# Interleaving of the Vector engine's row-max, softmax-normalise and relative-value pick work in self-attention

A Trainium2 kernel in raw Bass, reviewed for correctness before it was run.

## The reference

~~~python
import numpy as np
import jax
import jax.numpy as jnp
def _softmax(x, axis=-1):
    return jax.nn.softmax(x, axis=axis)
def _gelu(x):
    return jax.nn.gelu(x, approximate=True)
def _silu(x):
    return jax.nn.silu(x)
def _sigmoid(x):
    return jax.nn.sigmoid(x)
def _layernorm(x, axis=-1, eps=1e-05):
    m = jnp.mean(x, axis=axis, keepdims=True)
    v = jnp.var(x, axis=axis, keepdims=True)
    return (x - m) / jnp.sqrt(v + eps)
def _scatter_add(tgt, idx, src, axis=0):
    return tgt.at[idx].add(src)
def _segment_sum(src, seg, n):
    return jax.ops.segment_sum(src, seg, n)
kernel_name = 'mk_decoder_postln_d1_seqx_r4_91d84b'
def setup_inputs(seed: int=0):
    np.random.seed(seed)
    _w = jnp.asarray
    def _rec_inputs():
        import jax
        import jax.numpy as jnp
        _rk = jax.random.key(seed)
        x = -0.0002928 + 1 * jax.random.normal(jax.random.fold_in(_rk, 1), (16, 512, 256), jnp.float32)
        _lenS = 512 - jax.random.randint(jax.random.fold_in(_rk, 7), (16,), 0, max(1, 512 // 4) + 1, jnp.int32)
        _lenS2 = 64 - jax.random.randint(jax.random.fold_in(_rk, 8), (16,), 0, max(1, 64 // 4) + 1, jnp.int32)
        _ctx_1024P = jax.random.normal(jax.random.fold_in(_rk, 11), (16, 16, 256), jnp.float32)
        _ctx_1024c = jax.random.dirichlet(jax.random.fold_in(_rk, 511), 0.3 * jnp.ones((16,), jnp.float32), (16, 64))
        _ctx_1024t = jnp.einsum('bsk,bkd->bsd', _ctx_1024c, _ctx_1024P)
        _ctx_1024t = _ctx_1024t * jax.lax.rsqrt(jnp.mean(jnp.square(_ctx_1024t)) + 1e-12) * 0.953939
        ctx_1024 = -1.39393e-06 + 0.999914 * (_ctx_1024t + 0.3 * jax.random.normal(jax.random.fold_in(_rk, 611), (16, 64, 256), jnp.float32))
        _validS = jnp.arange(512)[None, :] < _lenS[:, None]
        _validS2 = jnp.arange(64)[None, :] < _lenS2[:, None]
        _causal = jnp.tril(jnp.ones((512, 512), dtype=bool))
        mask_1x1xSxS2_ik0 = jnp.where(jnp.broadcast_to(_validS2[0:1, None, None, :], (1, 1, 512, 64)), 0, 1).astype(jnp.int32)
        return (x, ctx_1024, mask_1x1xSxS2_ik0)
    x, ctx_1024, mask_1x1xSxS2_ik0 = _rec_inputs()
    def _L0_attn_setup():
        import jax, jax.numpy as jnp
        import numpy as np
        NUM_HEADS = 16
        MAX_REL = 128
        def _rel_embeds(table, q_len, k_len):
            dist = jnp.arange(q_len)[:, None] - jnp.arange(k_len)[None, :]
            idx = jnp.clip(dist, -MAX_REL, MAX_REL) + MAX_REL
            return table[idx]
        key = jax.random.key(seed)
        ks = jax.random.split(key, 11)
        B, T, E = (4, 256, 256)
        D = E // NUM_HEADS
        P = 2 * MAX_REL + 1
        s = 0.02
        return {'hidden_states': jax.random.normal(ks[0], (B, T, E), jnp.float32), 'Wq': jax.random.normal(ks[1], (E, E), jnp.float32) * s, 'bq': jax.random.normal(ks[2], (E,), jnp.float32) * s, 'Wk': jax.random.normal(ks[3], (E, E), jnp.float32) * s, 'bk': jax.random.normal(ks[4], (E,), jnp.float32) * s, 'Wv': jax.random.normal(ks[5], (E, E), jnp.float32) * s, 'bv': jax.random.normal(ks[6], (E,), jnp.float32) * s, 'Wo': jax.random.normal(ks[7], (E, E), jnp.float32) * s, 'bo': jax.random.normal(ks[8], (E,), jnp.float32) * s, 'rel_k_emb': jax.random.normal(ks[9], (P, D), jnp.float32) * s, 'rel_v_emb': jax.random.normal(ks[10], (P, D), jnp.float32) * s}
    _L0_attn_all = _L0_attn_setup()
    _L0_attn_in = {k: v for k, v in _L0_attn_all.items() if k in ('Wq', 'bq', 'Wk', 'bk', 'Wv', 'bv', 'Wo', 'bo', 'rel_k_emb', 'rel_v_emb')}
    del _L0_attn_all
    def _L0_xattn_setup():
        import jax, jax.numpy as jnp
        import numpy as np
        B, S, D, H = (2, 512, 256, 16)
        DK = D // H
        key = jax.random.key(seed)
        ks = jax.random.split(key, 12)
        sc = 1.0 / np.sqrt(D)
        inp = {'q': jax.random.normal(ks[0], (B, S, D), jnp.float32), 'k': jax.random.normal(ks[1], (B, S, D), jnp.float32), 'v': jax.random.normal(ks[2], (B, S, D), jnp.float32), 'mask': jnp.tril(jnp.ones((S, S), jnp.int32))[None, None], 'Wq': jax.random.normal(ks[3], (D, D), jnp.float32) * sc, 'bq': jax.random.normal(ks[4], (D,), jnp.float32) * 0.02, 'Wk': jax.random.normal(ks[5], (D, D), jnp.float32) * sc, 'bk': jax.random.normal(ks[6], (D,), jnp.float32) * 0.02, 'Wv': jax.random.normal(ks[7], (D, D), jnp.float32) * sc, 'bv': jax.random.normal(ks[8], (D,), jnp.float32) * 0.02, 'Wo': jax.random.normal(ks[9], (D, D), jnp.float32) * sc, 'bo': jax.random.normal(ks[10], (D,), jnp.float32) * 0.02}
        return inp
    _L0_xattn_all = _L0_xattn_setup()
    _L0_xattn_in = {k: v for k, v in _L0_xattn_all.items() if k in ('Wq', 'bq', 'Wk', 'bk', 'Wv', 'bv', 'Wo', 'bo')}
    del _L0_xattn_all
    def _L0_ffn_setup():
        import jax, jax.numpy as jnp
        import numpy as np
        B, S, H, I = (2, 512, 256, 128)
        E, K, G, TG = (64, 8, 8, 4)
        SCALE = 2.5
        CAP = 256
        key = jax.random.key(seed)
        ks = jax.random.split(key, 6)
        hidden_states = jax.random.normal(ks[0], (B, S, H), jnp.float32)
        gate_w = jax.random.normal(ks[1], (E, H), jnp.float32) * 0.02
        gate_bias = jax.random.normal(ks[2], (E,), jnp.float32) * 0.02
        w_gate = jax.random.normal(ks[3], (E, H, I), jnp.float32) * (1.0 / np.sqrt(H))
        w_up = jax.random.normal(ks[4], (E, H, I), jnp.float32) * (1.0 / np.sqrt(H))
        w_down = jax.random.normal(ks[5], (E, I, H), jnp.float32) * (1.0 / np.sqrt(I))
        return {'hidden_states': hidden_states, 'gate_w': gate_w, 'gate_bias': gate_bias, 'w_gate': w_gate, 'w_up': w_up, 'w_down': w_down}
    _L0_ffn_all = _L0_ffn_setup()
    _L0_ffn_in = {k: v for k, v in _L0_ffn_all.items() if k in ('gate_w', 'gate_bias', 'w_gate', 'w_up', 'w_down')}
    del _L0_ffn_all
    return {'x': x, 'ctx_1024': ctx_1024, 'mask_1x1xSxS2_ik0': mask_1x1xSxS2_ik0, 'L0_attn_Wq': _L0_attn_in['Wq'], 'L0_attn_bq': _L0_attn_in['bq'], 'L0_attn_Wk': _L0_attn_in['Wk'], 'L0_attn_bk': _L0_attn_in['bk'], 'L0_attn_Wv': _L0_attn_in['Wv'], 'L0_attn_bv': _L0_attn_in['bv'], 'L0_attn_Wo': _L0_attn_in['Wo'], 'L0_attn_bo': _L0_attn_in['bo'], 'L0_attn_rel_k_emb': _L0_attn_in['rel_k_emb'], 'L0_attn_rel_v_emb': _L0_attn_in['rel_v_emb'], 'L0_xattn_Wq': _L0_xattn_in['Wq'], 'L0_xattn_bq': _L0_xattn_in['bq'], 'L0_xattn_Wk': _L0_xattn_in['Wk'], 'L0_xattn_bk': _L0_xattn_in['bk'], 'L0_xattn_Wv': _L0_xattn_in['Wv'], 'L0_xattn_bv': _L0_xattn_in['bv'], 'L0_xattn_Wo': _L0_xattn_in['Wo'], 'L0_xattn_bo': _L0_xattn_in['bo'], 'L0_ffn_gate_w': _L0_ffn_in['gate_w'], 'L0_ffn_gate_bias': _L0_ffn_in['gate_bias'], 'L0_ffn_w_gate': _L0_ffn_in['w_gate'], 'L0_ffn_w_up': _L0_ffn_in['w_up'], 'L0_ffn_w_down': _L0_ffn_in['w_down']}
def reference(x, ctx_1024, mask_1x1xSxS2_ik0, L0_attn_Wq, L0_attn_bq, L0_attn_Wk, L0_attn_bk, L0_attn_Wv, L0_attn_bv, L0_attn_Wo, L0_attn_bo, L0_attn_rel_k_emb, L0_attn_rel_v_emb, L0_xattn_Wq, L0_xattn_bq, L0_xattn_Wk, L0_xattn_bk, L0_xattn_Wv, L0_xattn_bv, L0_xattn_Wo, L0_xattn_bo, L0_ffn_gate_w, L0_ffn_gate_bias, L0_ffn_w_gate, L0_ffn_w_up, L0_ffn_w_down):
    import jax
    import jax.numpy as jnp
    def _L0_attn_ref(hidden_states, Wq, bq, Wk, bk, Wv, bv, Wo, bo, rel_k_emb, rel_v_emb):
        import jax, jax.numpy as jnp
        import numpy as np
        NUM_HEADS = 16
        MAX_REL = 128
        def _rel_embeds(table, q_len, k_len):
            dist = jnp.arange(q_len)[:, None] - jnp.arange(k_len)[None, :]
            idx = jnp.clip(dist, -MAX_REL, MAX_REL) + MAX_REL
            return table[idx]
        B, T, E = hidden_states.shape
        H = NUM_HEADS
        D = E // H
        scaling = jnp.sqrt(jnp.asarray(D, hidden_states.dtype))
        q = hidden_states @ Wq.T + bq
        k = hidden_states @ Wk.T + bk
        v = hidden_states @ Wv.T + bv
        qh = q.reshape(B, T, H, D).transpose(0, 2, 1, 3)
        kh = k.reshape(B, T, H, D).transpose(0, 2, 1, 3)
        vh = v.reshape(B, T, H, D).transpose(0, 2, 1, 3)
        score1 = jnp.einsum('bhqd,bhkd->bhqk', qh, kh)
        rel_k = _rel_embeds(rel_k_emb, T, T)
        s2 = jnp.einsum('bhqd,qkd->qbhk', qh, rel_k)
        s2 = s2.reshape(T, H, B, T).transpose(2, 1, 0, 3)
        scores = (score1 + s2) / scaling
        attn = jax.nn.softmax(scores, axis=-1)
        w1 = jnp.einsum('bhqk,bhkd->bhqd', attn, vh)
        rel_v = _rel_embeds(rel_v_emb, T, T)
        se = attn.reshape(B * H, T, T).transpose(1, 0, 2)
        w2 = jnp.einsum('qnk,qkd->qnd', se, rel_v)
        w2 = w2.reshape(T, H, B, D).transpose(2, 1, 0, 3)
        out = (w1 + w2).transpose(0, 2, 1, 3).reshape(B, T, E)
        return out @ Wo.T + bo
    def _L0_xattn_ref(q, k, v, mask, Wq, bq, Wk, bk, Wv, bv, Wo, bo):
        import jax, jax.numpy as jnp
        import numpy as np
        B, S, D, H = (2, 512, 256, 16)
        DK = D // H
        b, s, _ = q.shape
        qh = (q @ Wq.T + bq).reshape(b, s, H, DK).transpose(0, 2, 1, 3)
        kh = (k @ Wk.T + bk).reshape(b, -1, H, DK).transpose(0, 2, 1, 3)
        vh = (v @ Wv.T + bv).reshape(b, -1, H, DK).transpose(0, 2, 1, 3)
        scores = jnp.einsum('bhqd,bhkd->bhqk', qh, kh) / np.sqrt(DK)
        scores = jnp.where(mask == 0, jnp.float32(-1000000000.0), scores)
        attn = jax.nn.softmax(scores, axis=-1)
        x = jnp.einsum('bhqk,bhkd->bhqd', attn, vh)
        x = x.transpose(0, 2, 1, 3).reshape(b, s, H * DK)
        return x @ Wo.T + bo
    def _L0_ffn_ref(hidden_states, gate_w, gate_bias, w_gate, w_up, w_down):
        import jax, jax.numpy as jnp
        import numpy as np
        B, S, H, I = (2, 512, 256, 128)
        E, K, G, TG = (64, 8, 8, 4)
        SCALE = 2.5
        CAP = 256
        b, s, h = hidden_states.shape
        x = hidden_states.reshape(-1, h)
        n = x.shape[0]
        logits = x.astype(jnp.float32) @ gate_w.astype(jnp.float32).T
        scores = jax.nn.sigmoid(logits)
        sfc = scores + gate_bias[None, :]
        group_scores = jax.lax.top_k(sfc.reshape(n, G, E // G), 2)[0].sum(-1)
        gidx = jax.lax.top_k(group_scores, TG)[1]
        gmask = jnp.zeros((n, G), bool).at[jnp.arange(n)[:, None], gidx].set(True)
        smask = jnp.repeat(gmask, E // G, axis=1)
        tmp = jnp.where(smask, sfc, -jnp.inf)
        topk_idx = jax.lax.top_k(tmp, K)[1]
        topk_w = jnp.take_along_axis(scores, topk_idx, axis=1)
        topk_w = topk_w / (topk_w.sum(-1, keepdims=True) + 1e-20)
        topk_w = topk_w * SCALE
        e = topk_idx.reshape(-1)
        token = jnp.repeat(jnp.arange(n), K)
        oh = jax.nn.one_hot(e, E, dtype=jnp.int32)
        pos = jnp.take_along_axis(jnp.cumsum(oh, 0) - 1, e[:, None], 1)[:, 0]
        valid = pos < CAP
        pos_c = jnp.where(valid, pos, CAP)
        buf = jnp.zeros((E, CAP + 1, h), x.dtype).at[e, pos_c].set(x[token])[:, :CAP]
        g = jnp.einsum('ech,ehi->eci', buf, w_gate)
        u = jnp.einsum('ech,ehi->eci', buf, w_up)
        y = jnp.einsum('eci,eih->ech', jax.nn.silu(g) * u, w_down)
        y_slots = y[e, jnp.minimum(pos, CAP - 1)]
        w_slot = topk_w.reshape(-1) * valid.astype(topk_w.dtype)
        out = jnp.zeros((n, h), jnp.float32).at[token].add(y_slots * w_slot[:, None])
        return out.reshape(b, s, h)
    x = _layernorm(x + _L0_attn_ref(x, L0_attn_Wq, L0_attn_bq, L0_attn_Wk, L0_attn_bk, L0_attn_Wv, L0_attn_bv, L0_attn_Wo, L0_attn_bo, L0_attn_rel_k_emb, L0_attn_rel_v_emb), axis=-1)
    x = _layernorm(x + _L0_xattn_ref(x, ctx_1024, ctx_1024, mask_1x1xSxS2_ik0, L0_xattn_Wq, L0_xattn_bq, L0_xattn_Wk, L0_xattn_bk, L0_xattn_Wv, L0_xattn_bv, L0_xattn_Wo, L0_xattn_bo), axis=-1)
    x = _layernorm(x + _L0_ffn_ref(x, L0_ffn_gate_w, L0_ffn_gate_bias, L0_ffn_w_gate, L0_ffn_w_up, L0_ffn_w_down), axis=-1)
    return x
_drawn_inputs = setup_inputs
def setup_inputs(seed=0):
    import zlib
    import numpy as np
    out = dict(_drawn_inputs(seed))
    spreads = {}
    factors = {'L0_attn_Wq': 5.675,
     'L0_attn_bq': 8.0,
     'L0_attn_Wk': 5.67,
     'L0_attn_bk': 8.0,
     'L0_attn_rel_k_emb': 8.0,
     'L0_attn_rel_v_emb': 2.675,
     'L0_xattn_bk': 8.0}
    for name, (base, spread) in spreads.items():
        noise = np.random.default_rng([zlib.crc32(name.encode()), seed]).standard_normal(out[name].shape)
        drawn = base * np.exp(spread * noise) if base else spread * noise
        out[name] = jnp.asarray(drawn.astype(out[name].dtype))
    for name, factor in factors.items():
        out[name] = (out[name] * factor).astype(out[name].dtype)
    return out
~~~

## The kernel before

This version passed the check below.

Parts that the change does not touch are left out, as marked.

~~~python
from contextlib import ExitStack
import numpy as np
import concourse.bass as bass
from concourse import mybir
from concourse.alu_op_type import AluOpType as ALU
ACT = mybir.ActivationFunctionType
F32 = mybir.dt.float32
I32 = mybir.dt.int32
U32 = mybir.dt.uint32
AX_X = mybir.AxisListType.X
P = 128
B, S, E = 16, 512, 256
H, D = 16, 16
MAXREL = 128
HALVES = E // P
QG = P // H
NG = S // QG
GT = P // QG
KT = S // P
TKW = 2 * S - QG
TVZ = 3 * P
SC = D ** -0.5
QT = S // P
SK = 64
TOK = B * S
NT = TOK // P
NX = 64
GE = 8
TOP_GROUPS = 4
CAP = 256
SLOT_A = SLOT_B = 16
SLOT_BITS = 4
ROUTE_SCALE = 2.5
NEG = -1e9
FAR = 1e30
TAKEN = -3e38
UNCHOSEN = 65536.0
EPS = 1e-5
HH = H // HALVES
NORM_STEPS = 3
CTX_STEPS = HALVES + B // 4
# ... lines 42 to 54 left out
def project_queries(nc, d, qs, far_scores):
    with ExitStack() as ctx:
        def sb(name, shape):
            return ctx.enter_context(nc.sbuf_tensor(name, shape, F32))
# ... lines 59 to 63 left out
        psQ = [ctx.enter_context(nc.psum_tensor(f"psQ{i}", [P, HALVES, S], F32)) for i in range(2)]
        psF = [ctx.enter_context(nc.psum_tensor(f"psF{i}", [H, S], F32)) for i in range(2)]
        w_in, projected, kept, far_ready, far_kept = (
            ctx.enter_context(nc.semaphore(n)) for n in ("wq_in", "q_projected", "q_kept", "far_ready", "far_kept"))
        x_in = [ctx.enter_context(nc.semaphore(f"xq_in{i}")) for i in range(2)]
        stored = [ctx.enter_context(nc.semaphore(f"q_stored{i}")) for i in range(2)]
        far_stored = [ctx.enter_context(nc.semaphore(f"far_stored{i}")) for i in range(2)]
# ... lines 71 to 117 left out
        def _(act):
            for b in range(B):
# ... lines 120 to 122 left out
                if b >= 2:
                    act.wait_ge(far_stored[b % 2], 16 * (b // 2))
                nc.scalar.activation(far[b % 2][:], psF[b % 2][:].rearrange("h (g j) -> h j g", j=QG), ACT.Copy).then_inc(far_kept, 1)
                act.wait_ge(far_kept, b + 1)
                act.dma_start(far_scores[b], far[b % 2][:]).then_inc(far_stored[b % 2], 16)
# ... lines 128 to 130 left out
def self_attention(nc, d, qs, far_scores, attnT, rel):
    with ExitStack() as ctx:
        def sb(name, shape, dt=F32):
            return ctx.enter_context(nc.sbuf_tensor(name, shape, dt))
        def ps(name, shape):
            return ctx.enter_context(nc.psum_tensor(name, shape, F32))
        def sem(name):
            return ctx.enter_context(nc.semaphore(name))
        HP = P // HALVES
# ... lines 140 to 187 left out
        max_ready = sem("max_ready")
        exp_ready = sem("exp_ready")
        norm_step = sem("norm_step")
        weights_ready = sem("weights_ready")
        transposed = sem("transposed")
        probsT_ready = sem("probsT_ready")
# ... lines 194 to 211 left out
        N_CONST = 16 * len(loads)
        projections = [("k", 0), ("k", 1)] + [("v", t) for t in range(KT)]
        KEYS, VALUES = slice(0, HALVES), slice(HALVES, None)
        HALF = len(projections) // 2
        REL_STORES = HALVES * QG * 16
        def near_tiles(tile):
            return [t for t in range(KT) if abs(t - tile) <= 1]
        def near_far(tile):
            near = near_tiles(tile)
            first, end = near[0] * P, (near[-1] + 1) * P
            return slice(first, end), (slice(end, S) if first == 0 else slice(0, first))
        def is_first(b):
            return isinstance(b, int) and b == 0
        block = ctx.enter_context(nc.Block())
        @block.sync
        def _(sp):
# ... lines 228 to 236 left out
            def load_qrep(b, half):
                head = qs[:, bass.ds(b * D, D), half * (S // 2):(half + 1) * (S // 2)].rearrange("h e s -> e h s")
                for j in range(QG):
                    sp.dma_start(qrep[half][j * D:(j + 1) * D, :, :], head).then_inc(qrep_in[half], 16)
            def load_far_scores(b):
                for a in range(HALVES):
                    for j in range(QG):
                        rows = slice((a * QG + j) * HH, (a * QG + j + 1) * HH)
                        sp.dma_start(far_in[rows, bass.ds(b % 2 * NG, NG)],
                                     far_scores[a * HH:(a + 1) * HH, bass.ds(b, 1), j, :].rearrange("h b g -> (h b) g"))\
                            .then_inc(far_scores_in, 16)
            def store_values(b, tile):
                sp.wait_ge(values_kept, b * KT + tile + 1)
# ... lines 250 to 252 left out
            def store_rel(b):
# ... lines 254 to 256 left out
                for a in range(HALVES):
                    for j in range(QG):
                        rows = slice((a * QG + j) * HH, (a * QG + j + 1) * HH)
                        dst = rel[a * HH:(a + 1) * HH, j::QG, bass.ds(b * D, D)]
                        sp.dma_start(dst, rel_out[rows, bass.ds(b % 2 * NG, NG), :]).then_inc(rel_stored, 16)
            def batch(b, more=True):
                if not is_first(b):
                    store_rel(b - 1)
                if more:
                    sp.wait_ge(projected, (b + 1) * len(projections))
                    load_x(b + 1)
                if not is_first(b):
                    sp.wait_ge(qdiag_ready, b * NG)
                    sp.wait_ge(max_ready, b * NG)
                if more:
                    load_q(b + 1)
                    load_far_scores(b + 1)
                if not is_first(b):
                    load_qrep(b, 1)
                    store_values(b - 1, KT - 1)
                store_values(b, 0)
                if more:
                    sp.wait_ge(qdiag_ready, b * NG + NG // 2)
                    load_qrep(b + 1, 0)
# ... lines 281 to 288 left out
            with sp.Fori(1, B - 1) as b:
                batch(b)
            batch(B - 1, more=False)
            store_values(B - 1, KT - 1)
            store_rel(B - 1)
# ... lines 294 to 297 left out
        def _(pool):
# ... lines 299 to 301 left out
            def build(b, i, n, half, first=False):
                if not first:
                    pool.wait_ge(scores_ready, b * NG + i - 1)
                for a in range(HALVES):
                    nc.gpsimd.tensor_tensor(
                        qdiag[n][:, a, :, :],
                        qT[:, bass.ds(b % 2 * HALVES + a, 1), bass.ds(i * QG, QG)].rearrange("p a q -> p (a q)").unsqueeze(2).to_broadcast([P, QG, HH]),
                        head_mask[:].unsqueeze(1).to_broadcast([P, QG, HH]), ALU.mult)
                nc.gpsimd.tensor_tensor(
                    qdiag[n][:, HALVES:, :, :],
                    qrep[half][:, :, bass.ds((i - half * (NG // 2)) * QG, QG)].rearrange("p (a h) j -> p a j h", a=HALVES),
                    query_mask[:].unsqueeze(1).unsqueeze(3).to_broadcast([P, HALVES, QG, HH]), ALU.mult)\
                    .then_inc(qdiag_ready, 1)
            def batch(b):
                pool.wait_ge(q_in, b * 16 + 16)
                for half in range(2):
                    pool.wait_ge(qrep_in[half], (b + 1) * 16 * QG)
                    i = half * (NG // 2)
                    build(b, i, 0, half, first=is_first(b) and half == 0)
                    build(b, i + 1, 1, half, first=is_first(b) and half == 0)
                    with pool.Fori(half * (NG // 4) + 1, (half + 1) * (NG // 4)) as t:
                        build(b, t * 2, 0, half)
# ... lines 324 to 328 left out
        def _(pe):
            pe.wait_ge(consts_in, N_CONST)
            pe.wait_ge(ones_set, 2)
            def project(b, part):
                pe.wait_ge(x_in, b * 16 + 16)
                for n, (kind, m) in list(enumerate(projections))[part]:
                    if n >= 2:
                        pe.wait_ge(kept_act if n % 2 else kept_dve, b * HALF + n // 2)
                    if n % 2 and not is_first(b):
                        pe.wait_ge(values_kept, b * KT - (kind == "k"))
                    dst = psP[n % 2]
                    for a in range(HALVES):
                        if kind == "v":
                            nc.tensor.matmul(dst[:, 0:E], xT[:, a, m * P:(m + 1) * P], wv[:, a, :],
                                             start=a == 0, stop=False)
                        else:
                            mm = nc.tensor.matmul(dst[:], wk[:, a, m * P:(m + 1) * P], xT[:, a, :], start=a == 0, stop=a == HALVES - 1)
                    if kind == "v":
# ... lines 347 to 351 left out
            def scores(b, i, n, tile, first=False):
                pe.wait_ge(qdiag_ready, b * NG + i + 1)
                if not first:
                    pe.wait_ge(exp_ready, b * NG + i - 1)
                for a in range(HALVES):
                    nc.tensor.matmul(psS[n][a * HP:(a + 1) * HP, :], qdiag[n][:, a, :, :].rearrange("p j h -> p (j h)"),
                                     kT[:, a, :], start=True, stop=False)
                near, _ = near_far(tile)
                nc.tensor.matmul(psS[n][:, near], qdiag[n][:, HALVES:, :, :].rearrange("p a j h -> p (a j h)"),
                                 relk[:, bass.ds(S - QG - i * QG + near.start, near.stop - near.start)],
                                 start=False, stop=True).then_inc(scores_ready, 1)
            def transpose(b, i, n):
                pe.wait_ge(weights_ready, b * NG + i + 1)
                for t in range(KT):
                    mm = nc.tensor.transpose(psT[n][:, t, :], probs[n][:, t * P:(t + 1) * P], ident[:])
                mm.then_inc(transposed, 1)
            def rel_part(b, i, n, tile):
                pe.wait_ge(probsT_ready, b * NG + i + 1)
                if not (is_first(b) and isinstance(i, int) and i < 2):
                    pe.wait_ge(rel_read, b * NG + i - 1)
                near = near_tiles(tile)
                for t in near:
                    weights = probsT[tile % 2][:, t, i % GT, :]
                    mm = nc.tensor.matmul(psR[n][:, 0:P], weights, relv[:, bass.ds((i * QG + (1 - t) * P) * D, P)],
                                          start=t == near[0], stop=t == near[-1])
                mm.then_inc(rel_ready, 1)
            def values(b, tile):
                if tile == 0:
                    pe.wait_ge(kept_dve, b * HALF + HALF)
                    pe.wait_ge(kept_act, b * HALF + HALF)
                if not (is_first(b) and tile == 0):
                    pe.wait_ge(values_kept, b * KT + tile)
                for c in range(H // 4):
# ... lines 385 to 393 left out
                mm.then_inc(values_ready, 1)
            def batch(b, more=True):
                for i in range(3, NG):
                    scores(b, i, i % 2, i // GT)
                    transpose(b, i - 2, i % 2)
                    rel_part(b, i - 3, (i - 3) % 2, (i - 3) // GT)
                    if i == 3:
                        project(b, VALUES)
                    if i > GT and i % GT == 2:
                        values(b, i // GT - 1)
                    if more and i == NG - GT + 5:
                        project(b + 1, KEYS)
                transpose(b, NG - 2, 0)
                rel_part(b, NG - 3, 1, KT - 1)
                if more:
                    keys_kept(b + 1)
                    scores(b + 1, 0, 0, 0)
                if more:
                    scores(b + 1, 1, 1, 0)
                transpose(b, NG - 1, 1)
                rel_part(b, NG - 2, 0, KT - 1)
                if more:
                    scores(b + 1, 2, 0, 0)
                    transpose(b + 1, 0, 0)
# ... lines 418 to 426 left out
            with pe.Fori(1, B - 1) as b:
                batch(b)
            batch(B - 1, more=False)
        @block.scalar
        def _(act):
            act.wait_ge(consts_in, N_CONST)
            def project(b, part):
                for n, (kind, m) in list(enumerate(projections))[part]:
# ... lines 435 to 437 left out
                    if kind == "v":
                        mm = nc.scalar.activation(v[:, m, 0:E], psP[1][:, 0:E], ACT.Copy)
                    else:
                        mm = nc.scalar.activation(kT[:, m, :], psP[1][:],
                                                  ACT.Identity, bias=bk[:, m:m + 1])
                    mm.then_inc(kept_act, 1)
            def exp(b, i, n, tile):
                act.wait_ge(max_ready, b * NG + i + 1)
                for side, keys in enumerate(near_far(tile)):
                    mm = nc.scalar.activation(
                        probs[n][:, keys], psS[n][:, keys], ACT.Exp, bias=negmax[n][:, side:side + 1],
                        accum_out=sums[:, bass.ds(b % 2 * NG + i, 1), side:side + 1].rearrange("p g i -> p (g i)"))
                mm.then_inc(exp_ready, 1)
            def keep(b, i, n, tile):
                act.wait_ge(transposed, b * NG + i + 1)
                if isinstance(i, int) and i % GT == 0 and not (is_first(b) and tile < 2):
                    act.wait_ge(values_ready, b * KT + tile - 1)
                nc.scalar.activation(probsT[tile % 2][:, :, bass.ds(i - tile * GT, 1), :].rearrange("p t g r -> p t (g r)"),
                                     psT[n][:], ACT.Copy).then_inc(probsT_ready, 1)
            def keep_values(b, tile):
                act.wait_ge(values_ready, b * KT + tile + 1)
                if not (is_first(b) and tile < 2):
                    act.wait_ge(values_stored[tile % 2], (b * KT // 2 + tile // 2) * 4 * 16)
                nc.scalar.activation(values_out[tile % 2][:], psV, ACT.Copy).then_inc(values_kept, 1)
            def step(b, i, n, tile=None):
                keep(b, i - 2, n, (i - 2) // GT if tile is None else tile)
                exp(b, i, n, i // GT if tile is None else tile)
            def batch(b, more=True):
                step(b, 3, 1)
                if not is_first(b):
                    keep_values(b - 1, KT - 1)
                project(b, VALUES)
                for tile in range(KT):
                    if tile:
                        for i in range(tile * GT, tile * GT + 4):
                            step(b, i, i % 2)
                        keep_values(b, tile - 1)
                    with act.Fori(tile * GT // 2 + 2, (tile + 1) * GT // 2) as t:
                        step(b, t * 2, 0, tile)
                        step(b, t * 2 + 1, 1, tile)
                if more:
                    act.wait_ge(scores_ready, (b + 1) * NG)
                    project(b + 1, KEYS)
                keep(b, NG - 2, 0, KT - 1)
                if more:
                    exp(b + 1, 0, 0, 0)
                keep(b, NG - 1, 1, KT - 1)
                if more:
                    exp(b + 1, 1, 1, 0)
                    keep(b + 1, 0, 0, 0)
                    exp(b + 1, 2, 0, 0)
            project(0, KEYS)
            exp(0, 0, 0, 0)
            exp(0, 1, 1, 0)
            keep(0, 0, 0, 0)
            exp(0, 2, 0, 0)
            batch(0)
            with act.Fori(1, B - 1) as b:
                batch(b)
            batch(B - 1, more=False)
            keep_values(B - 1, KT - 1)
        @block.vector
        def _(dve):
            dve.wait_ge(consts_in, N_CONST)
            def project(b, part):
                for n, (kind, m) in list(enumerate(projections))[part]:
                    if n % 2:
                        continue
                    dve.wait_ge(projected, b * len(projections) + n + 1)
                    if kind == "v":
                        mm = nc.vector.tensor_copy(v[:, m, 0:E], psP[0][:, 0:E])
                    else:
                        mm = nc.vector.tensor_scalar(kT[:, m, :], psP[0][:],
                                                     bk[:, m:m + 1], None, ALU.add)
                    mm.then_inc(kept_dve, 1)
            def far_scores_arrived(b):
                dve.wait_ge(far_scores_in, (b + 1) * 16 * HALVES * QG)
            def rowmax(b, i, n, tile):
                dve.wait_ge(scores_ready, b * NG + i + 1)
                for side, keys in enumerate(near_far(tile)):
                    last = nc.vector.tensor_reduce(part_max[n][:, side:side + 1], psS[n][:, keys], AX_X, ALU.max, negate=True)
                last.then_inc(part_max_ready, 1)
                dve.wait_ge(part_max_ready, b * NG + i + 1)
                near, beyond = part_max[n][:, 0:1], part_max[n][:, 1:2]
                far_score = far_in[:, bass.ds(b % 2 * NG + i, 1)]
                nc.vector.tensor_scalar(negmax[n][:, 0:1], beyond, far_score, near, ALU.subtract, ALU.min)
                nc.vector.tensor_scalar(negmax[n][:, 1:2], near, far_score, beyond, ALU.add, ALU.min).then_inc(max_ready, 1)
            def normalise(b, i, n):
                g = b * NG + i
                at = b % 2 * NG + i
                dve.wait_ge(exp_ready, g + 1)
                nc.vector.tensor_reduce(total[n][:], sums[:, bass.ds(at, 1), :].rearrange("p g i -> p (g i)"), AX_X, ALU.add).then_inc(norm_step, 1)
                dve.wait_ge(norm_step, 2 * g + 1)
                nc.vector.reciprocal(inv[:, bass.ds(at, 1)], total[n][:]).then_inc(norm_step, 1)
                dve.wait_ge(norm_step, 2 * g + 2)
                nc.vector.tensor_scalar(probs[n][:], probs[n][:], inv[:, bass.ds(at, 1)], None, ALU.mult).then_inc(weights_ready, 1)
            def pick(b, i, n):
                dve.wait_ge(rel_ready, b * NG + i + 1)
                nc.vector.tensor_tensor(picked[n][:], psR[n][:, 0:P], out_mask[:], ALU.mult).then_inc(rel_read, 1)
                dve.wait_ge(rel_read, b * NG + i + 1)
                nc.vector.tensor_reduce(rel_out[:, bass.ds(b % 2 * NG + i, 1), :].rearrange("p g e -> p (g e)"),
                                        picked[n][:].rearrange("p (j e) -> p e j", e=D), AX_X, ALU.add).then_inc(reduced, 1)
            def finish(b):
                chain = Chain(dve, finish_step, 2, b)
                groups = bass.ds(b % 2 * NG, NG)
                dve.wait_ge(reduced, b * NG + NG)
                half = NG // 2
                chain.link(nc.vector.tensor_tensor(far[:], sums[:, groups, 1], inv[:, groups], ALU.mult))
                for side in range(2):
                    last = nc.vector.tensor_tensor(
                        far_out[:, side * half:(side + 1) * half, :], far[:, side * half:(side + 1) * half].unsqueeze(2).to_broadcast([P, half, D]),
                        relv_far[:, side, :].unsqueeze(1).to_broadcast([P, half, D]), ALU.mult)
                chain.link(last)
                nc.vector.tensor_tensor(rel_out[:, groups, :], rel_out[:, groups, :], far_out[:], ALU.add).then_inc(finished, 1)
                chain.end()
            def step(b, i, n, tile=None):
                rowmax(b, i, n, i // GT if tile is None else tile)
                normalise(b, i - 1, 1 - n)
                if not (isinstance(i, int) and i < 4):
                    pick(b, i - 4, n)
            def batch(b, more=True):
                if not is_first(b):
                    dve.wait_ge(rel_free, b)
                step(b, 3, 1)
                project(b, VALUES)
                for tile in range(KT):
                    if tile:
                        for i in range(tile * GT, tile * GT + 4):
                            step(b, i, i % 2)
                    with dve.Fori(tile * GT // 2 + 2, (tile + 1) * GT // 2) as t:
                        step(b, t * 2, 0, tile)
                        step(b, t * 2 + 1, 1, tile)
                if more:
                    dve.wait_ge(scores_ready, (b + 1) * NG)
                    project(b + 1, KEYS)
                    far_scores_arrived(b + 1)
                    rowmax(b + 1, 0, 0, 0)
                normalise(b, NG - 1, 1)
                pick(b, NG - 4, 0)
                if more:
                    rowmax(b + 1, 1, 1, 0)
                    normalise(b + 1, 0, 0)
                pick(b, NG - 3, 1)
                if more:
                    rowmax(b + 1, 2, 0, 0)
                    normalise(b + 1, 1, 1)
                pick(b, NG - 2, 0)
                pick(b, NG - 1, 1)
                finish(b)
            project(0, KEYS)
            far_scores_arrived(0)
            rowmax(0, 0, 0, 0)
            rowmax(0, 1, 1, 0)
            normalise(0, 0, 0)
            rowmax(0, 2, 0, 0)
            normalise(0, 1, 1)
            batch(0)
            with dve.Fori(1, B - 1) as b:
                batch(b)
            batch(B - 1, more=False)
def take_moments(nc, r, stats, moments, engine, step, base, moments_ready):
    for t in range(QT):
        last = nc.vector.bn_stats(stats[:, t, :], r[:, t, :])
    last.then_inc(step, 1)
    engine.wait_ge(step, base + 1)
    engine.sem_inc(step, 1)
    for t in range(QT):
        last = nc.vector.bn_aggr(moments[:, t, :], stats[:, t, :])
    last.then_inc(moments_ready, 1)
def deviation(nc, act, turn, moments, rstd, eps, moments_ready, deviation_ready):
    act.wait_ge(moments_ready, turn + 1)
    nc.scalar.activation(rstd[:], moments[:, :, 1], ACT.Sqrt, bias=eps[:]).then_inc(deviation_ready, 1)
def apply_norm(nc, r, out, moments, rstd, engine, step, base, turn, deviation_ready):
    engine.wait_ge(deviation_ready, turn + 1)
    nc.vector.reciprocal(rstd[:], rstd[:]).then_inc(step, 1)
    engine.wait_ge(step, base + 3)
    for t in range(QT):
        last = nc.vector.tensor_scalar(out[:, t, :], r[:, t, :], moments[:, t, 0:1], rstd[:, t:t + 1],
                                       ALU.subtract, ALU.mult)
    return last
def cross_attention(nc, d, attnT, rel, x2_rows, acc_rows, gate_scores):
    with ExitStack() as ctx:
        def sb(name, shape, dt=F32):
            return ctx.enter_context(nc.sbuf_tensor("x_" + name, shape, dt))
        def ps(name, shape):
            return ctx.enter_context(nc.psum_tensor("x_" + name, shape, F32))
        def sem(name):
            return ctx.enter_context(nc.semaphore("x_" + name))
        PAIRS = H // 2
        wo, wq, wk, wv, wo2 = (sb(n, [P, HALVES, E]) for n in ("wo", "wq", "wk", "wv", "wo2"))
        wg = sb("wg", [P, HALVES, NX])
        bo, bo2 = sb("bo", [P, E]), sb("bo2", [P, E])
        bv, ones = sb("bv", [1, E]), sb("ones", [1, P])
        bq, bqs, bk = (sb(n, [P, HALVES]) for n in ("bq", "bqs", "bk"))
        ident = sb("ident", [P, P])
        half_mask = sb("half_mask", [P, HH])
        pair_mask = sb("pair_mask", [P, 2 * D])
        mask_in = sb("mask_in", [P, QT, SK], I32)
        keep = sb("keep", [P, QT, SK])
        fill = sb("fill", [P, QT, SK])
        ctxT = sb("ctxT", [P, HALVES, B // 2, 2, SK])
# ... lines 639 to 649 left out
        prT = sb("prT", [P, PAIRS, QT, P])
        negmax, inv = (sb(n, [P, QT, H]) for n in ("negmax", "inv"))
        stats1, stats2 = sb("stats1", [P, QT, 6]), sb("stats2", [P, QT, 6])
        moments1, moments2 = sb("moments1", [P, QT, 2]), sb("moments2", [P, QT, 2])
# ... lines 654 to 683 left out
        shifted = sem("shifted")
        exp_ready = sem("exp_ready")
        weights_ready = sem("weights_ready")
        x1_ready = sem("x1_ready")
        x2_ready = sem("x2_ready")
# ... lines 689 to 706 left out
        N_W = 16 * len(weights)
        class Uses:
            def __init__(self, first, turn):
                self.first, self.turn = first, turn
            def at(self, b, name, x, z):
                if b is None:
                    return self.first.index(name)
                names = [n for n in self.turn if (x or n[0] != "x") and (z or n[0] != "z")]
                n = names.index(name) + len(self.first)
                if isinstance(b, int) and b == 0:
                    return n
                return b * len(self.turn) + n - sum(m[0] == "z" for m in self.turn)
# ... lines 719 to 771 left out
        def _(pool):
# ... lines 773 to 784 left out
            def diag_k(b):
                for a in range(HALVES):
                    mm = nc.gpsimd.tensor_tensor(
                        kdiag[:, a, :, :], kT[:, a, bass.ds(b, 1), :].to_broadcast([P, HH, SK]),
                        half_mask[:].unsqueeze(2).to_broadcast([P, HH, SK]), ALU.mult)
                mm.then_inc(kdiag_ready, 1)
            def diag_v(b):
                nc.gpsimd.tensor_tensor(
                    vdiag[:], v[:, bass.ds(b, 1), :].rearrange("p b (g c) -> p (b g) c", c=2 * D),
                    pair_mask[:].unsqueeze(1).to_broadcast([P, PAIRS, 2 * D]), ALU.mult).then_inc(vdiag_ready, 1)
            def tiles(b, t0):
                for t in (t0, t0 + 1):
# ... lines 797 to 825 left out
        def _(pe):
# ... lines 827 to 895 left out
            def transpose_weights(b, t, at):
                pe.wait_ge(weights_ready, b * QT + t + 1)
                for c in range(2):
                    bank = take("T", at, c)
# ... lines 900 to 912 left out
            def turn(b, x=True, z=True):
# ... lines 914 to 917 left out
                pe.wait_ge(kdiag_ready, b + 1)
                in_sbuf(usesT.at(None, "x_q", True, True) if isinstance(b, int) and b == 0
                        else atT("x_a" if x else "w0") - 1)
                scores(b, 0)
# ... lines 922 to 961 left out
        def _(act):
# ... lines 963 to 969 left out
            def queries(at):
                act.wait_ge(bankT_full, 2 * at + 1)
                nc.scalar.activation(qT[:, 0, :], flat(bankT[0]), ACT.Identity, bias=bqs[:, 0:1], scale=SC).then_inc(bankT_empty[0], 1)
            def exp(b, t):
                act.wait_ge(shifted, b * QT + t + 1)
                nc.scalar.activation(pr[t % 2][:], sc[t % 2][:], ACT.Exp).then_inc(exp_ready, 1)
            def keep_weights(t, at):
                for c in range(2):
                    act.wait_ge(bankT_full, 2 * at + c + 1)
                    nc.scalar.activation(prT[:, 4 * c:4 * c + 4, t, :], bankT[c][:], ACT.Copy).then_inc(bankT_empty[c], 1)
            def gate(at):
                for i in range(2):
                    act.wait_ge(bankR_full, 2 * at + i + 1)
                    nc.scalar.activation(eneg[:, 2 * i:2 * i + 2, :], bankR[i][:, :, 0:NX], ACT.Exp, scale=-1.0).then_inc(bankR_empty[i], 1)
            def turn(b, x=True, z=True):
                def atT(name):
# ... lines 986 to 1018 left out
        def _(dve):
# ... lines 1020 to 1025 left out
            nc.vector.tensor_scalar(keep[:], mask_in[:], 0, None, ALU.not_equal)
            nc.vector.tensor_scalar(fill[:], mask_in[:], 0, NEG, ALU.is_equal, ALU.mult).then_inc(mask_ready, 1)
            n = 0
            for half in range(2):
# ... lines 1030 to 1051 left out
            def queries(at):
                dve.wait_ge(bankT_full, 2 * at + 2)
                nc.vector.tensor_scalar(qT[:, 1, :], flat(bankT[1]), bq[:, 1:2], SC, ALU.add, ALU.mult).then_inc(bankT_empty[1], 1)
            def residual(at, x, r):
                for i in range(2):
# ... lines 1057 to 1073 left out
            def take_scores(b, t):
                dve.wait_ge(bankS_full, b * QT + t + 1)
                nc.vector.tensor_tensor(sc[t % 2][:], bankS[t % 2][:], keep[:, t, :].unsqueeze(1).to_broadcast([P, H, SK]),
                                        ALU.mult).then_inc(bankS_empty, 1)
            def rowmax(b, t):
                dve.wait_ge(filled, b * QT + t + 1)
                nc.vector.tensor_reduce(negmax[:, t, :], sc[t % 2][:], AX_X, ALU.max, negate=True).then_inc(max_ready, 1)
            def divide(b, t):
                step = b * 2 * QT + 2 * t
                dve.wait_ge(exp_ready, b * QT + t + 1)
                nc.vector.tensor_reduce(inv[:, t, :], pr[t % 2][:], AX_X, ALU.add).then_inc(soft_step, 1)
                dve.wait_ge(soft_step, step + 1)
                nc.vector.reciprocal(inv[:, t, :], inv[:, t, :]).then_inc(soft_step, 1)
                dve.wait_ge(soft_step, step + 2)
                nc.vector.tensor_tensor(pr[t % 2][:], pr[t % 2][:], inv[:, t, :].unsqueeze(2).to_broadcast([P, H, SK]),
                                        ALU.mult).then_inc(weights_ready, 1)
            def gate(b, at):
                for i in range(2):
                    dve.wait_ge(bankR_empty[i], at + 2)
                nc.vector.tensor_scalar(eneg[:], eneg[:], 1.0, None, ALU.add).then_inc(gate_step, 1)
                dve.wait_ge(gate_step, 2 * b + 1)
                nc.vector.reciprocal(gate_scores[:, bass.ds(b * QT, QT), :], eneg[:]).then_inc(gate_step, 1)
            def turn(b, x=True, z=True):
                def atT(name):
# ... lines 1098 to 1141 left out
def route(nc, d, gate_scores, slot_token, slot_weight, slot_index, slot_scale):
    with ExitStack() as ctx:
        def sb(name, shape, dt=F32):
            return ctx.enter_context(nc.sbuf_tensor("r_" + name, shape, dt))
        def sem(name):
            return ctx.enter_context(nc.semaphore("r_" + name))
        G = NX // GE
        CH = 512 // NX
# ... lines 1150 to 1175 left out
        banks = [ctx.enter_context(nc.psum_tensor(f"r_bank{i}", [P, 512], F32)) for i in range(8)]
# ... lines 1177 to 1194 left out
        NCHUNK = NT // CH
# ... lines 1196 to 1236 left out
        def _(pool):
# ... lines 1238 to 1240 left out
            for g in range(G):
                for c in range(NCHUNK):
                    pool.wait_ge(onehot_ready, n + 1)
                    s = second[n % 2]
                    nc.gpsimd.tensor_tensor(
                        s[:, 1].rearrange("p t e b -> p t (e b)"), s[:, 0].rearrange("p t e b -> p t (e b)"),
                        token1[:, c * CH:(c + 1) * CH].unsqueeze(2).to_broadcast([P, CH, GE * SLOT_B]),
                        ALU.mult).then_inc(token_ready, 1)
                    n += 1
        @block.vector
        def _(dve):
# ... lines 1252 to 1320 left out
            for g in range(G):
                e = slice(g * GE, (g + 1) * GE)
                for c in range(NCHUNK):
# ... lines 1324 to 1331 left out
                    dve.wait_ge(onehot_ready, n + 1)
                    v.tensor_tensor(s[:, 2], s[:, 0], gate_scores[:, t, e].unsqueeze(3).to_broadcast(shape), ALU.mult).then_inc(second_ready, 1)
                    n += 1
                dve.wait_ge(chunk_done, n)
# ... lines 1336 to 1348 left out
def experts(nc, d, x2_rows, acc_rows, slot_index, slot_scale):
    with ExitStack() as ctx:
        def sb(name, shape, dt=F32):
            return ctx.enter_context(nc.sbuf_tensor("e_" + name, shape, dt))
        def sem(name):
            return ctx.enter_context(nc.semaphore("e_" + name))
        NS = 4
# ... lines 1356 to 1363 left out
        bankT, bankH, bankY = ([ctx.enter_context(nc.psum_tensor(f"e_{n}{i}", [P, 2, CAP], F32)) for i in range(2)]
# ... lines 1365 to 1386 left out
        def _(pool):
# ... lines 1388 to 1406 left out
            AHEAD = 3
# ... lines 1408 to 1482 left out
        def _(dve):
            def product(e, s, first=False):
                dve.wait_ge(silu_ready, e + 1)
                if not first:
                    dve.wait_ge(down_done, e - 1)
                nc.vector.tensor_tensor(hidden[s % 2][:], silu[s % 2][:], bankH[s % 2][:, 1, :], ALU.mult).then_inc(hidden_ready, 1)
            def scale(e, t, s, first=False):
                dve.wait_ge(down_done, e + 1)
                if not first:
# ... lines 1492 to 1506 left out
def final_norm(nc, acc_rows, out):
    with ExitStack() as ctx:
        def sb(name, shape, dt=F32):
            return ctx.enter_context(nc.sbuf_tensor("f_" + name, shape, dt))
        def sem(name):
            return ctx.enter_context(nc.semaphore("f_" + name))
# ... lines 1513 to 1626 left out
def program(nc, d, out):
    qs = nc.dram_tensor("q_scratch", [B, E, S], F32).ap()
    far_scores = nc.dram_tensor("far_scores_scratch", [B, H, QG, NG], F32).ap()
    attnT = nc.dram_tensor("attn_scratch", [B, E, S], F32).ap()
    rel = nc.dram_tensor("rel_scratch", [B, S, E], F32).ap()
    x2_rows = nc.dram_tensor("x2_scratch", [TOK + CAP, E], F32).ap()
    acc_rows = [nc.dram_tensor(f"acc_scratch{i}", [TOK + CAP, E], F32).ap() for i in range(2)]
    slot_token = nc.dram_tensor("slot_token_scratch", [NX * CAP], F32).ap()
    slot_weight = nc.dram_tensor("slot_weight_scratch", [NX * CAP], F32).ap()
    project_queries(nc, d, qs, far_scores)
    self_attention(nc, d, qs, far_scores, attnT, rel)
    with (nc.sbuf_tensor("gate_scores", [P, NT, NX], F32) as gate_scores,
          nc.sbuf_tensor("slot_index", [P, 2 * NX], U32) as slot_index,
          nc.sbuf_tensor("slot_scale", [P, 2 * NX], F32) as slot_scale):
# ... lines 1641 to 1645 left out
def kernel(**inputs):
# ... lines 1647 to 1651 left out
    d = {k: nc.dram_tensor(f"in_{k}", v.shape, mybir.dt.from_np(v.dtype), kind="ExternalInput").ap()
         for k, v in arrays.items()}
    out = nc.dram_tensor("out", [B, S, E], F32, kind="ExternalOutput").ap()
# ... lines 1655 to 1658 left out
~~~

## The change

In each self-attention step the Vector engine ran three short dependent chains one after another, waiting inside each chain for its own previous instruction. The change splits the chains into stages (`maxima`, `exponents_bias`, `add_sums`, `invert`, `scale`, `pick`, `collect`). A new `work` function issues the stages of the three groups alternately, so one chain's latency is covered by the others' instructions. The prologue, steady loop and batch boundary all use `work`, with `None` for a group that has no part. The arithmetic and semaphore totals are meant to stay the same.

~~~diff
--- before.py
+++ after.py
@@ -509,35 +509,51 @@
                     else:
                         mm = nc.vector.tensor_scalar(kT[:, m, :], psP[0][:],
                                                      bk[:, m:m + 1], None, ALU.add)
                     mm.then_inc(kept_dve, 1)
-            def far_scores_arrived(b):
-                dve.wait_ge(far_scores_in, (b + 1) * 16 * HALVES * QG)
-            def rowmax(b, i, n, tile):
+            def maxima(b, i, n, tile):
                 dve.wait_ge(scores_ready, b * NG + i + 1)
                 for side, keys in enumerate(near_far(tile)):
                     last = nc.vector.tensor_reduce(part_max[n][:, side:side + 1], psS[n][:, keys], AX_X, ALU.max, negate=True)
                 last.then_inc(part_max_ready, 1)
+            def exponents_bias(b, i, n):
                 dve.wait_ge(part_max_ready, b * NG + i + 1)
                 near, beyond = part_max[n][:, 0:1], part_max[n][:, 1:2]
                 far_score = far_in[:, bass.ds(b % 2 * NG + i, 1)]
                 nc.vector.tensor_scalar(negmax[n][:, 0:1], beyond, far_score, near, ALU.subtract, ALU.min)
                 nc.vector.tensor_scalar(negmax[n][:, 1:2], near, far_score, beyond, ALU.add, ALU.min).then_inc(max_ready, 1)
-            def normalise(b, i, n):
-                g = b * NG + i
-                at = b % 2 * NG + i
-                dve.wait_ge(exp_ready, g + 1)
-                nc.vector.tensor_reduce(total[n][:], sums[:, bass.ds(at, 1), :].rearrange("p g i -> p (g i)"), AX_X, ALU.add).then_inc(norm_step, 1)
-                dve.wait_ge(norm_step, 2 * g + 1)
-                nc.vector.reciprocal(inv[:, bass.ds(at, 1)], total[n][:]).then_inc(norm_step, 1)
-                dve.wait_ge(norm_step, 2 * g + 2)
-                nc.vector.tensor_scalar(probs[n][:], probs[n][:], inv[:, bass.ds(at, 1)], None, ALU.mult).then_inc(weights_ready, 1)
+            def add_sums(b, i, n):
+                dve.wait_ge(exp_ready, b * NG + i + 1)
+                nc.vector.tensor_reduce(total[n][:], sums[:, bass.ds(b % 2 * NG + i, 1), :].rearrange("p g i -> p (g i)"), AX_X, ALU.add)\
+                    .then_inc(norm_step, 1)
+            def invert(b, i, n):
+                dve.wait_ge(norm_step, 2 * (b * NG + i) + 1)
+                nc.vector.reciprocal(inv[:, bass.ds(b % 2 * NG + i, 1)], total[n][:]).then_inc(norm_step, 1)
+            def scale(b, i, n):
+                dve.wait_ge(norm_step, 2 * (b * NG + i) + 2)
+                nc.vector.tensor_scalar(probs[n][:], probs[n][:], inv[:, bass.ds(b % 2 * NG + i, 1)], None, ALU.mult).then_inc(weights_ready, 1)
             def pick(b, i, n):
                 dve.wait_ge(rel_ready, b * NG + i + 1)
                 nc.vector.tensor_tensor(picked[n][:], psR[n][:, 0:P], out_mask[:], ALU.mult).then_inc(rel_read, 1)
+            def collect(b, i, n):
                 dve.wait_ge(rel_read, b * NG + i + 1)
                 nc.vector.tensor_reduce(rel_out[:, bass.ds(b % 2 * NG + i, 1), :].rearrange("p g e -> p (g e)"),
                                         picked[n][:].rearrange("p (j e) -> p e j", e=D), AX_X, ALU.add).then_inc(reduced, 1)
+            def work(n, tile, maxima_of, scale_of, pick_of):
+                if maxima_of:
+                    maxima(*maxima_of, n, tile)
+                if scale_of:
+                    add_sums(*scale_of, 1 - n)
+                if pick_of:
+                    pick(*pick_of, n)
+                if maxima_of:
+                    exponents_bias(*maxima_of, n)
+                if scale_of:
+                    invert(*scale_of, 1 - n)
+                if pick_of:
+                    collect(*pick_of, n)
+                if scale_of:
+                    scale(*scale_of, 1 - n)
             def finish(b):
                 chain = Chain(dve, finish_step, 2, b)
                 groups = bass.ds(b % 2 * NG, NG)
                 dve.wait_ge(reduced, b * NG + NG)
@@ -550,12 +566,10 @@
                 chain.link(last)
                 nc.vector.tensor_tensor(rel_out[:, groups, :], rel_out[:, groups, :], far_out[:], ALU.add).then_inc(finished, 1)
                 chain.end()
             def step(b, i, n, tile=None):
-                rowmax(b, i, n, i // GT if tile is None else tile)
-                normalise(b, i - 1, 1 - n)
-                if not (isinstance(i, int) and i < 4):
-                    pick(b, i - 4, n)
+                work(n, i // GT if tile is None else tile, (b, i), (b, i - 1),
+                     None if isinstance(i, int) and i < 4 else (b, i - 4))
             def batch(b, more=True):
                 if not is_first(b):
                     dve.wait_ge(rel_free, b)
                 step(b, 3, 1)
@@ -569,29 +583,20 @@
                         step(b, t * 2 + 1, 1, tile)
                 if more:
                     dve.wait_ge(scores_ready, (b + 1) * NG)
                     project(b + 1, KEYS)
-                    far_scores_arrived(b + 1)
-                    rowmax(b + 1, 0, 0, 0)
-                normalise(b, NG - 1, 1)
-                pick(b, NG - 4, 0)
-                if more:
-                    rowmax(b + 1, 1, 1, 0)
-                    normalise(b + 1, 0, 0)
-                pick(b, NG - 3, 1)
-                if more:
-                    rowmax(b + 1, 2, 0, 0)
-                    normalise(b + 1, 1, 1)
-                pick(b, NG - 2, 0)
-                pick(b, NG - 1, 1)
+                    dve.wait_ge(far_scores_in, (b + 2) * 16 * HALVES * QG)
+                following = [(b + 1, i) if more else None for i in range(3)]
+                work(0, 0, following[0], (b, NG - 1), (b, NG - 4))
+                work(1, 0, following[1], following[0], (b, NG - 3))
+                work(0, 0, following[2], following[1], (b, NG - 2))
+                work(1, 0, None, None, (b, NG - 1))
                 finish(b)
             project(0, KEYS)
-            far_scores_arrived(0)
-            rowmax(0, 0, 0, 0)
-            rowmax(0, 1, 1, 0)
-            normalise(0, 0, 0)
-            rowmax(0, 2, 0, 0)
-            normalise(0, 1, 1)
+            dve.wait_ge(far_scores_in, 16 * HALVES * QG)
+            work(0, 0, (0, 0), None, None)
+            work(1, 0, (0, 1), (0, 0), None)
+            work(0, 0, (0, 2), (0, 1), None)
             batch(0)
             with dve.Fori(1, B - 1) as b:
                 batch(b)
             batch(B - 1, more=False)
~~~

## The check

The check is the build for the chip, then a run in the instruction-level simulator with its race detector on. The run must end, and the outputs must be finite and agree with the reference within bounds. The ways it can end:

A. it passes
B. a data race: two accesses to the same memory (SBUF, PSUM or DRAM) that nothing orders, a PSUM bank conflict among them
C. a semaphore race: a wait that different increments can meet, or an increment or clear that is not ordered with a wait and can change what the wait sees
D. deadlock or hang: instructions wait on each other for ever, whether the build finds the cycle, the simulator stops, or the run times out
E. NaN or inf turns up in an output or on the way
F. wrong values: finite, but they differ from the reference by more than the check allows
G. a read of memory that was never written or still holds another tile's data, or an access out of bounds
H. the build refuses the kernel: no space, an operand or instruction that the hardware rules do not allow, or a check of the builder such as low-precision accumulation
I. the chip stops the program with an error

## The review, before the run

Constants: QG = 8, NG = 64, GT = 16, KT = 4. Only the Vector stream changes. The main risks are a new wait cycle and a lost order between two uses of a buffer.

**Deadlock, steady state.** `max_ready(i)` now comes after the waits on `exp_ready(i-1)` and `rel_ready(i-4)`, and `weights_ready(i-1)` comes after the pick.
- `exp(i-1)` needs `max_ready(i-1)` from the previous `work`. It also follows `keep(i-3)`, which needs `transpose(i-3)` and so `scale(i-3)`, issued in work i-2. There is no cycle.
- `rel_part(i-4)` stands in PE trip i-1, before `scores(i)`. `maxima(i)` has therefore already implied it. It needs transposes only up to i-3.
- `scores(i)` needs `exp(i-2)`, which is earlier.

**Deadlock, batch boundary (least trusted).** PE order is `transpose(62)`, `rel_part(61)`, `scores(b+1,0)`, `scores(b+1,1)`, `transpose(63)`, `rel_part(62)`, `scores(b+1,2)`, `transpose(b+1,0)`.
- First work: `maxima(b+1,0)` needs scale 62 and pick 59, both in step 63. `exp(63)` is already reachable.
- Second work: `add_sums(b+1,0)` needs `keep(62)` and `max_ready(b+1,0)`. Both are available.
- Third work: `scores(b+1,2)` needs `transpose(63)`, so scale 63 (first work), and `rel_part(62)`, so pick 60 (first work). `exp(b+1,1)` needs `keep(63)` and the second work's bias.
- Fourth work: `rel_part(63)` is not shown. Behind `transpose(b+1,0)` it needs scale (b+1,0), from the second work.

`keep(b+1,0)` precedes `exp(b+1,2)` on ACT and needs the same scale. With `more=False` the `None` entries leave the same operations as before. In the prologue, `exp(0)` precedes the `add_sums` of the second work. Step 3 has no pick and needs only `exp(2)`.

**Counts.** `norm_step` is 2g+1 after `add_sums` and 2g+2 after `invert`. `scale` waits for the latter before the next `add_sums` can issue. `part_max_ready`, `rel_read`, `reduced`, `max_ready` and `weights_ready` still rise once per group, in group order across batches. The far-score wait `(b + 2) * 16 * HALVES * QG` equals the old `far_scores_arrived(b + 1)`, and the prologue value equals the old one for batch 0.

**Buffer reuse.**
- `part_max[n]`: rewritten by `maxima(i+2)`. `add_sums(i)` in work i+1 has waited on `exp_ready(i)`, hence on the bias that read it.
- `negmax[n]`: `exponents_bias(i)` follows `scores_ready(i)`, for which PE waited on `exp(i-2)`.
- `picked[n]`: between `collect(j)` and `pick(j+2)`, the other parity's collect waits on a `rel_read` increment from a later Vector instruction. This also holds in the last batch, where only picks remain. `finish` waits on `reduced`.
- `total[n]`: the previous `invert` was awaited by its `scale`.
- `probs[n]`: `exp(i+1)` follows `keep(i-1)`, which follows `transpose(i-1)`, which follows `scale(i-1)`.
- `psT[n]`: `transpose(i)` is still behind `exp(i)` through `scale(i)`, and ACT ran `keep(i-2)` first.
- `psS`, `psR`: same semaphore edges as before. PE rewrites them only after `exp_ready` or `rel_read`.
- `inv`, `sums`: still chosen by `b % 2`. `finish` reads after group 63's scale has awaited its reciprocal.
- `far_in`: SP reloads it after `max_ready`, still on the last reader.

The Trainium skill's VectorE page says the drain does not make a same-engine read-after-write safe. Every such pair here keeps its semaphore wait: partial maxima, total, inverse and picked.

**Python and build.** Parities match the old calls: `scale_of` gets `1 - n`, giving 1, 0, 1 at the boundary, and picks get 0, 1, 0, 1. The tuples are non-empty, so their truth does not depend on loop expressions. The tile argument is 0 for next-batch maxima, as before. Operands and instruction count are unchanged. Register use in the loop cannot be seen, but the expressions are the old ones.

**Numerics.** The same operations act on the same data.

Chances: A 93%, B 2%, C 1%, D 2%, E 0.3%, F 0.7%, G 0.3%, H 0.5%, I 0.2%.

Forecast: A

## The result

The version passed the check.

## Why

The change adds no instruction and no semaphore. It moves Vector-engine instructions, so it could fail by a new wait cycle, a lost order on a reused tile, or a wrong group or parity passed to `work`. The passing run agrees with the trace on all three.

**Wait cycles.** `exponents_bias` of group i, which raises `max_ready`, now stands behind two more waits.
- The first is `add_sums` of group i-1 on `exp_ready`. `exp(i-1)` needs `max_ready` of i-1, raised in the previous `work`. On ACT it also follows `keep(i-3)`, whose transpose needs the `scale` of i-3 from `work` i-2. Both are earlier in the Vector stream.
- The second is `pick` of group i-4 on `rel_ready`. In the PE loop, `rel_part(b, i - 3, ...)` follows `scores` and `transpose` in each trip, so `rel_part` of i-4 stands in trip i-1, before `scores` of i. `maxima` has already waited for `scores`, so this wait adds nothing.

Two slips would have closed a cycle (not run).
- In `work`, `add_sums` precedes `exponents_bias`. With the same group as `scale_of` and `maxima_of`, `add_sums` would wait for an `exp` that waits for a `max_ready` raised later in the same stream.
- `pick` precedes `scale`. With a lag of 2, `pick` would wait for `rel_part` of i-2. On PE that stands behind `transpose` of i-1, which waits for the `scale` of i-1 later in the same `work`.

**Batch boundary.**
- The first `work` needs `scores(b + 1, 0, 0, 0)`. Behind `transpose` 62 and `rel_part` 61, that needs `scale` 62 and `rel_read` at b·64+60, so pick 59. Step 63 supplies both.
- The third `work` needs `scores(b + 1, 2, 0, 0)`. That needs `scale` 63 and pick 60 from the first, and `exp` of (b+1, 0), reached by the second.
- With `more=False` the three entries are `None` and only the old operations remain.

**Reused tiles.**
- `part_max[n]` is rewritten by `maxima` two groups on. In between, `add_sums` waits for the `exp` that followed the bias instructions reading it.
- `total[n]` is read by `invert`, and `scale` waits for that increment: `2 * (b * NG + i) + 2`.
- `picked[n]` is read by `collect`. Before its next write, the other parity's `collect` waits on `rel_read`, raised by a later Vector instruction.
- `psS` is rewritten after `exp_ready`, and `psR` after `rel_read`.

**Counts and arguments.** Only one group per `work` uses `norm_step`, and its two increments are both awaited before the next group starts. Starting a second group's `add_sums` before the first group's `invert` would have let the two `add_sums` increments meet the 2g+2 wait of the first group's `scale` without its `invert` (not run). `scale_of` takes parity `1 - n`: 1, 0, 1 at the boundary, as before. The far-score wait `(b + 2) * 16 * HALVES * QG` equals the old call for b+1.

**Not settled.** The PE lines holding `rel_part` 63 and the PE prologue are left out. The review's placing of `rel_part` 63 is an inference from the printed part of the PE batch, which reaches `transpose(b + 1, 0, 0)` without it; the pass does not contradict it. Nothing shown says whether the interleaving saves time.

## On a chip

A simulator pass leaves open whether the interleaving is faster on a chip: no timing is shown. The Trainium skill's VectorE page warns that high-rate semaphore increments from one engine can deadlock another on trn2, and advises spacing dense on-completion increments from several engines. The code keeps the number of increments but spaces them differently, and nothing shown tests that.

## The review in hindsight

The forecast of A was right. The deciding step was to write down what `max_ready` of group i newly depends on and to place each term in the other engines' streams. "`rel_part(i-4)` stands in PE trip i-1, before `scores(i)`" showed that the pick wait costs nothing beyond the wait in `maxima`. Tracing `exp(i-1)` back to the previous `work` closed the other edge.

The review then repeated this with group numbers for the four boundary calls, where the regular lag is written out by hand. It also checked the same-engine rewrites of `part_max`, `total` and `picked`, naming the wait that covers each.

One step is an inference. "Behind `transpose(b+1,0)` it needs scale (b+1,0)" places `rel_part` 63 in the left-out lines that follow the printed part of the PE batch, which does not hold it. The review says the call is not shown, and the outcome does not contradict it.

## What to carry to other kernels

When separate chains on one in-order engine are interleaved, list for each signal the waits that now stand before it. Place the producer of each wait in its own engine's stream, and check that it never needs something issued later in the interleaved stream. Do this with real group numbers for the prologue, the batch boundary and the last batch, as well as the steady loop. Keep a semaphore wait on each same-engine read of a fresh result, since the Trainium skill's VectorE page says the drain between Vector instructions does not make that read safe.
